# Adding the decoder and output-projection biases by ScalarE seeds in PSUM instead of K=1 matmuls, with the block loop unrolled

A Trainium2 kernel in raw Bass, reviewed for correctness before it was run.

## The reference

~~~python
import numpy as np
import jax
import jax.numpy as jnp
def _softmax(x, axis=-1):
    return jax.nn.softmax(x, axis=axis)
def _gelu(x):
    return jax.nn.gelu(x, approximate=True)
def _silu(x):
    return jax.nn.silu(x)
def _sigmoid(x):
    return jax.nn.sigmoid(x)
def _layernorm(x, axis=-1, eps=1e-05):
    m = jnp.mean(x, axis=axis, keepdims=True)
    v = jnp.var(x, axis=axis, keepdims=True)
    return (x - m) / jnp.sqrt(v + eps)
def _scatter_add(tgt, idx, src, axis=0):
    return tgt.at[idx].add(src)
def _segment_sum(src, seg, n):
    return jax.ops.segment_sum(src, seg, n)
kernel_name = 'mk_recurrent_d1_jaxref_r2_365b4e'
def setup_inputs(seed: int=0):
    np.random.seed(seed)
    _w = jnp.asarray
    def _L0_attn_setup():
        import jax, jax.numpy as jnp
        import numpy as np
        BATCH, SEQ, D_MODEL, D_STATE, TIMESCALE = (4, 1024, 512, 64, 2)
        EPS = 1e-06
        def _reference_tuple_inner(x, w_in, b_in, A, Bm, Cm, Dv, w_out, b_out, g_norm):
            B, L, D = x.shape
            S = A.shape[1]
            ts = TIMESCALE
            x_sub = x[:, ::ts] if ts > 1 else x
            x_sub = x_sub * jax.lax.rsqrt(jnp.mean(jnp.square(x_sub), axis=-1, keepdims=True) + EPS) * g_norm
            xz = jnp.einsum('bld,ed->ble', x_sub, w_in) + b_in
            x_proj, gate = jnp.split(xz, 2, axis=-1)
            c_sum = Cm.sum(axis=0)
            h0 = jnp.zeros((B, D, S), dtype=x.dtype)
            def step(h, xt):
                h = jnp.tanh(h * A + xt[:, :, None] * Bm)
                y = h @ c_sum + Dv * xt
                return (h, y)
            h_last, ys = jax.lax.scan(step, h0, jnp.swapaxes(x_proj, 0, 1))
            out = jnp.swapaxes(ys, 0, 1)
            out = out * jax.nn.silu(gate)
            out = jnp.einsum('bld,ed->ble', out, w_out) + b_out
            if ts > 1:
                out = jnp.repeat(out, ts, axis=1)[:, :L]
            return (out, h_last)
        key = jax.random.key(seed)
        ks = jax.random.split(key, 6)
        D, S = (D_MODEL, D_STATE)
        return {'x': jax.random.normal(ks[0], (BATCH, SEQ, D), dtype=jnp.float32), 'w_in': jax.random.normal(ks[1], (2 * D, D), dtype=jnp.float32) * 0.02, 'b_in': jnp.zeros((2 * D,), dtype=jnp.float32), 'A': jax.random.normal(ks[2], (D, S), dtype=jnp.float32) * 0.01, 'Bm': jax.random.normal(ks[3], (D, S), dtype=jnp.float32) * 0.01, 'Cm': jax.random.normal(ks[4], (D, S), dtype=jnp.float32) * 0.01, 'Dv': jnp.ones((D,), dtype=jnp.float32), 'w_out': jax.random.normal(ks[5], (D, D), dtype=jnp.float32) * 0.02, 'b_out': jnp.zeros((D,), dtype=jnp.float32), 'g_norm': jnp.ones((D,), dtype=jnp.float32)}
    _L0_attn_in = _L0_attn_setup()
    def _L0_ffn_setup():
        import jax, jax.numpy as jnp
        import numpy as np
        B, S, D, H, M, E, K = (8, 1024, 512, 1024, 64, 8, 2)
        EH = H // 2
        def _layernorm(x, g, b, eps=1e-05):
            mu = jnp.mean(x, axis=-1, keepdims=True)
            var = jnp.var(x, axis=-1, keepdims=True)
            return (x - mu) * jax.lax.rsqrt(var + eps) * g + b
        key = jax.random.key(seed)
        ks = jax.random.split(key, 16)
        sc = lambda *shape: 1.0 / np.sqrt(shape[0])
        return {'inputs_embeds': jax.random.normal(ks[0], (B, S, D), jnp.float32), 'W_enc': jax.random.normal(ks[1], (D, H), jnp.float32) * sc(D), 'b_enc': jnp.zeros((H,), jnp.float32), 'W_s2c': jax.random.normal(ks[2], (H, M), jnp.float32) * sc(H), 'b_s2c': jnp.zeros((M,), jnp.float32), 'Wr': jax.random.normal(ks[3], (M, E), jnp.float32) * sc(M), 'br': jnp.zeros((E,), jnp.float32), 'W1': jax.random.normal(ks[4], (E, M, EH), jnp.float32) * sc(M), 'b1': jnp.zeros((E, EH), jnp.float32), 'W2': jax.random.normal(ks[5], (E, EH, M), jnp.float32) * sc(EH), 'b2': jnp.zeros((E, M), jnp.float32), 'W_c2s': jax.random.normal(ks[6], (M, H), jnp.float32) * sc(M), 'b_c2s': jnp.zeros((H,), jnp.float32), 'W_dec': jax.random.normal(ks[7], (H, D), jnp.float32) * sc(H), 'b_dec': jnp.zeros((D,), jnp.float32), 'ln_g': jnp.ones((D,), jnp.float32), 'ln_b': jnp.zeros((D,), jnp.float32)}
    _L0_ffn_in = _L0_ffn_setup()
    _d = {'L0_attn_x': _L0_attn_in['x'], 'L0_attn_w_in': _L0_attn_in['w_in'], 'L0_attn_b_in': _L0_attn_in['b_in'], 'L0_attn_A': _L0_attn_in['A'], 'L0_attn_Bm': _L0_attn_in['Bm'], 'L0_attn_Cm': _L0_attn_in['Cm'], 'L0_attn_Dv': _L0_attn_in['Dv'], 'L0_attn_w_out': _L0_attn_in['w_out'], 'L0_attn_b_out': _L0_attn_in['b_out'], 'L0_attn_g_norm': _L0_attn_in['g_norm'], 'L0_ffn_W_enc': _L0_ffn_in['W_enc'], 'L0_ffn_b_enc': _L0_ffn_in['b_enc'], 'L0_ffn_W_s2c': _L0_ffn_in['W_s2c'], 'L0_ffn_b_s2c': _L0_ffn_in['b_s2c'], 'L0_ffn_Wr': _L0_ffn_in['Wr'], 'L0_ffn_br': _L0_ffn_in['br'], 'L0_ffn_W1': _L0_ffn_in['W1'], 'L0_ffn_b1': _L0_ffn_in['b1'], 'L0_ffn_W2': _L0_ffn_in['W2'], 'L0_ffn_b2': _L0_ffn_in['b2'], 'L0_ffn_W_c2s': _L0_ffn_in['W_c2s'], 'L0_ffn_b_c2s': _L0_ffn_in['b_c2s'], 'L0_ffn_W_dec': _L0_ffn_in['W_dec'], 'L0_ffn_b_dec': _L0_ffn_in['b_dec'], 'L0_ffn_ln_g': _L0_ffn_in['ln_g'], 'L0_ffn_ln_b': _L0_ffn_in['ln_b']}
    _x0 = _d['L0_attn_x']
    _d['L0_attn_x'] = jax.random.normal(jax.random.fold_in(jax.random.key(seed), 1), (4, 4096, 512), dtype=_x0.dtype)
    del _x0
    return _d
def reference(L0_attn_x, L0_attn_w_in, L0_attn_b_in, L0_attn_A, L0_attn_Bm, L0_attn_Cm, L0_attn_Dv, L0_attn_w_out, L0_attn_b_out, L0_attn_g_norm, L0_ffn_W_enc, L0_ffn_b_enc, L0_ffn_W_s2c, L0_ffn_b_s2c, L0_ffn_Wr, L0_ffn_br, L0_ffn_W1, L0_ffn_b1, L0_ffn_W2, L0_ffn_b2, L0_ffn_W_c2s, L0_ffn_b_c2s, L0_ffn_W_dec, L0_ffn_b_dec, L0_ffn_ln_g, L0_ffn_ln_b):
    def _L0_attn_ref(x, w_in, b_in, A, Bm, Cm, Dv, w_out, b_out, g_norm):
        import jax, jax.numpy as jnp
        import numpy as np
        BATCH, SEQ, D_MODEL, D_STATE, TIMESCALE = (4, 1024, 512, 64, 2)
        EPS = 1e-06
        def _reference_tuple_inner(x, w_in, b_in, A, Bm, Cm, Dv, w_out, b_out, g_norm):
            B, L, D = x.shape
            S = A.shape[1]
            ts = TIMESCALE
            x_sub = x[:, ::ts] if ts > 1 else x
            x_sub = x_sub * jax.lax.rsqrt(jnp.mean(jnp.square(x_sub), axis=-1, keepdims=True) + EPS) * g_norm
            xz = jnp.einsum('bld,ed->ble', x_sub, w_in) + b_in
            x_proj, gate = jnp.split(xz, 2, axis=-1)
            c_sum = Cm.sum(axis=0)
            h0 = jnp.zeros((B, D, S), dtype=x.dtype)
            def step(h, xt):
                h = jnp.tanh(h * A + xt[:, :, None] * Bm)
                y = h @ c_sum + Dv * xt
                return (h, y)
            h_last, ys = jax.lax.scan(step, h0, jnp.swapaxes(x_proj, 0, 1))
            out = jnp.swapaxes(ys, 0, 1)
            out = out * jax.nn.silu(gate)
            out = jnp.einsum('bld,ed->ble', out, w_out) + b_out
            if ts > 1:
                out = jnp.repeat(out, ts, axis=1)[:, :L]
            return (out, h_last)
        return _reference_tuple_inner(x, w_in, b_in, A, Bm, Cm, Dv, w_out, b_out, g_norm)[0]
    def _L0_ffn_ref(inputs_embeds, W_enc, b_enc, W_s2c, b_s2c, Wr, br, W1, b1, W2, b2, W_c2s, b_c2s, W_dec, b_dec, ln_g, ln_b):
        import jax, jax.numpy as jnp
        import numpy as np
        B, S, D, H, M, E, K = (8, 1024, 512, 1024, 64, 8, 2)
        EH = H // 2
        def _layernorm(x, g, b, eps=1e-05):
            mu = jnp.mean(x, axis=-1, keepdims=True)
            var = jnp.var(x, axis=-1, keepdims=True)
            return (x - mu) * jax.lax.rsqrt(var + eps) * g + b
        b, s, d = inputs_embeds.shape
        spikes_enc = jax.nn.sigmoid(inputs_embeds @ W_enc + b_enc)
        flat = spikes_enc.reshape(b * s, -1)
        cont = flat @ W_s2c + b_s2c
        probs = jax.nn.softmax(cont @ Wr + br, axis=-1)
        topk_w, topk_idx = jax.lax.top_k(probs, K)
        topk_w = topk_w / jnp.sum(topk_w, axis=-1, keepdims=True)
        gate = jnp.sum(jax.nn.one_hot(topk_idx, E, dtype=cont.dtype) * topk_w[..., None], axis=1)
        h = jax.nn.relu(jnp.einsum('tm,emh->eth', cont, W1) + b1[:, None, :])
        y = jnp.einsum('eth,ehm->etm', h, W2) + b2[:, None, :]
        expert_out = jnp.einsum('etm,te->tm', y, gate)
        spikes_moe = jax.nn.sigmoid(expert_out @ W_c2s + b_c2s)
        spikes_moe = spikes_moe.reshape(b, s, -1)
        decoded = spikes_moe @ W_dec + b_dec
        return _layernorm(decoded, ln_g, ln_b)
    x = L0_attn_x
    xn = _layernorm(x, axis=-1)
    s = _L0_attn_ref(xn, L0_attn_w_in, L0_attn_b_in, L0_attn_A, L0_attn_Bm, L0_attn_Cm, L0_attn_Dv, L0_attn_w_out, L0_attn_b_out, L0_attn_g_norm)
    g = _silu(_L0_ffn_ref(xn, L0_ffn_W_enc, L0_ffn_b_enc, L0_ffn_W_s2c, L0_ffn_b_s2c, L0_ffn_Wr, L0_ffn_br, L0_ffn_W1, L0_ffn_b1, L0_ffn_W2, L0_ffn_b2, L0_ffn_W_c2s, L0_ffn_b_c2s, L0_ffn_W_dec, L0_ffn_b_dec, L0_ffn_ln_g, L0_ffn_ln_b))
    x = x + s * g
    return x
_drawn_inputs = setup_inputs
def setup_inputs(seed=0):
    import zlib
    import numpy as np
    out = dict(_drawn_inputs(seed))
    spreads = {'L0_attn_b_in': (0.0, 0.69),
     'L0_attn_Dv': (1.0, 0.6),
     'L0_attn_b_out': (0.0, 0.1),
     'L0_attn_g_norm': (1.0, 0.6),
     'L0_ffn_b_enc': (0.0, 0.8),
     'L0_ffn_b_s2c': (0.0, 0.8),
     'L0_ffn_br': (0.0, 0.8),
     'L0_ffn_b1': (0.0, 0.8),
     'L0_ffn_b2': (0.0, 2.0),
     'L0_ffn_b_c2s': (0.0, 2.0),
     'L0_ffn_b_dec': (0.0, 0.532),
     'L0_ffn_ln_g': (1.0, 0.6),
     'L0_ffn_ln_b': (0.0, 0.8)}
    factors = {'L0_attn_A': 24.041,
     'L0_attn_Bm': 8.0,
     'L0_attn_Cm': 8.0,
     'L0_ffn_W_enc': 8.0,
     'L0_ffn_W_s2c': 7.544,
     'L0_ffn_Wr': 8.0,
     'L0_ffn_W1': 8.0,
     'L0_ffn_W2': 8.0,
     'L0_ffn_W_c2s': 8.0}
    for name, (base, spread) in spreads.items():
        noise = np.random.default_rng([zlib.crc32(name.encode()), seed]).standard_normal(out[name].shape)
        drawn = base * np.exp(spread * noise) if base else spread * noise
        out[name] = jnp.asarray(drawn.astype(out[name].dtype))
    for name, factor in factors.items():
        out[name] = (out[name] * factor).astype(out[name].dtype)
    return out
~~~

## The kernel before

This version passed the check below.

Parts that the change does not touch are left out, as marked.

~~~python
from contextlib import ExitStack
import numpy as np
import concourse.bass as bass
from concourse import mybir
F32 = mybir.dt.float32
ALU = mybir.AluOpType
ACT = mybir.ActivationFunctionType
AX = mybir.AxisListType
P = 128
B = 4
D = 512
S = 64
SP = 32
F = S // SP
STEPS = 32
QUAD = 4
NQ = STEPS // QUAD
CK = 4
RING = 8
KD = D // P
H = 1024
KH = H // P
M = 64
MA = M + 1
E = 8
EH = 512
T2 = 2 * P
NFILL = 34
LN_EPS = 1e-5
RMS_EPS = 1e-6
FILL_ENC, FILL_FIN, FILL_XT, FILL_WIN, FILL_CONTE, FILL_W1, FILL_C2S, FILL_DEC = 0, 4, 6, 8, 10, 14, 30, 33
SP_CHUNK = (-10, 0, 9, 10, 12, 12, 12, 12)
SP_X = -31
SP_STORE_SCRATCH = -17
SP_RESIDUAL = (36, 48)
SP_STORE_OUT = 55
POOL_PROJ_SCALE = -25
POOL_GATE_MUL = -3
POOL_DEC_SCALE = (32, 35)
POOL_DEC_SILU = (38, 40)
POOL_FIN_SKIP = 31
POOL_FIN_GATE = 36
POOL_FIN_ADD = (53, 59)
ACT_PROJ_NORM = -24.5
ACT_PROJ_EVAC = (-24.5, -23.5)
ACT_GATE_SIG = -4
ACT_SPIKES = (0.5, 2.5, 3.5, 4.5)
ACT_CONTT_COPY = 5.5
ACT_LOGITS_COPY = 6.5
ACT_ROUTE_SIG = 9.5
ACT_SCALE_CONT = (9.5, 10.5)
ACT_CONTET_COPY = (11.5, 11.5, 12.5, 12.5)
ACT_GATET_COPY = 12.5
ACT_RELU = (13.5, 13.5, 14.5, 14.5, 15.5, 15.5, 16.5, 16.5, 17.5, 17.5, 18.5, 19.5, 20, 20.5, 21.5, 21.5)
ACT_EO_COPY = 22.5
ACT_SPIKES_AGAIN = (23.5, 24.5, 25.5, 25.5)
ACT_DEC_SIG = (35.5, 39)
ACT_FIN_EVAC = 38
PE_Y = (5, 15, 18, 22, 29, 32, 34, 36)
PE_PROJ_TRANSPOSE = (-22, -21)
PE_PROJ_IN = (-20, -18)
PE_ENCODE = (2, 4, 4, 4)
PE_CONTROLLER = 6
PE_ROUTER = 8
PE_CONTET = (17, 17, 18, 18)
PE_GATET = 18
PE_EXPERTS = (19, 19, 19, 19, 19, 20, 22, 24, 28)
PE_TO_SPIKES = (31, 31, 31, 31)
PE_DECODE = (33, 33)
PE_FIN_TRANSPOSE = 39
PE_FIN_OUT = 41
DVE_PROJ_STATS = -25.5
DVE_PROJ_EVAC = (-21.25, -20.25)
DVE_ROUTE = (7.25, 7.5, 7.75, 7.75, 8, 8.25, 9, 9.75)
DVE_ROUTE_GATE = 10
DVE_DEC_STATS = (28.75, 31.75)
DVE_DEC_CENTRE = (30.75, 36.75)
DVE_DEC_NORM = (32.75, 37.75)
DVE_FIN_Y = 34.75
DVE_FIN_MUL = 40.5
DVE_PROJ_AGGR = -25.5
DVE_DEC_AGGR = (29.75, 33.75)
def build(nc, x, w_inT, b_in, A_T, B_T, Cm, Dv, w_outT, b_out, g_norm, W_enc, b_enc, W_s2c, b_s2c,
          Wr, br, W1, b1, W2, b2, W_c2s, b_c2s, W_dec, b_dec, ln_g, ln_b, out):
    NB = x.shape[1] // (2 * STEPS)
    LAST = NB - 1
    LT = NB * STEPS
    x_rows = x.rearrange("b (i m j q) d -> i j m b (q d)", m=NQ, j=QUAD, q=2)
    out_rows = out.rearrange("b (i m j q) d -> i j m b (q d)", m=NQ, j=QUAD, q=2)
    scratch = nc.dram_tensor("x_proj_scratch", (B, LT, D), F32, kind="Internal").ap()
    scratch_rows = scratch.rearrange("b (i m j) d -> i j m b d", m=NQ, j=QUAD)
    scratch_chunk = scratch.rearrange("b (i c t) d -> i c b (t d)", c=STEPS // CK, t=CK)
    with ExitStack() as ctx:
        def sb(name, shape):
            return ctx.enter_context(nc.sbuf_tensor(name, shape, F32))
        def pb(name, shape):
            return ctx.enter_context(nc.psum_tensor(name, shape, F32))
        def sem(name):
            return ctx.enter_context(nc.semaphore(name))
        w_in = sb("w_in", [P, KD, 2 * D])
        w_out = sb("w_out", [P, KD, D])
        w_enc = sb("w_enc", [P, KD, H])
        w_s2c = sb("w_s2c", [P, KH, M])
        w_r = sb("w_r", [P, E + M])
        w_1 = sb("w_1", [P, E, EH])
        w_2 = sb("w_2", [P, E * EH // P, M])
        w_c2s = sb("w_c2s", [P, H])
        w_dec = sb("w_dec", [P, KH, D])
        bt = sb("bt", [P, F, D])
        bias_rows = sb("bias_rows", [P, D])
        ones = sb("ones", [P, P])
        b_in_all = sb("b_in_all", [P, 2 * D])
        ln_g_all = sb("ln_g_all", [P, D])
        ln_b_all = sb("ln_b_all", [P, D])
        dv_all = sb("dv_all", [P, D])
        b_enc_col = sb("b_enc_col", [P, KH])
        b_c2s_col = sb("b_c2s_col", [P, KH])
        g_col = sb("g_col", [P, KD])
        cont_bias = sb("cont_bias", [P, 1])
        ident = sb("ident", [P, P])
        before = sb("before", [P, E, E])
        c_wide = sb("c_wide", [P, F, 2 * SP - 4])
        minus_half = sb("minus_half", [P, 2])
        minus_one = sb("minus_one", [P, 2])
        ln_eps = sb("ln_eps", [P, 2])
        rms_eps = sb("rms_eps", [P, 2])
        h = sb("h", [P, RING, F, D])
        xb = sb("xb", [P, 2, CK, D])
        u = sb("u", [P, 2, F, D])
        xbuf = sb("xbuf", [P, 2, D])
        xres = sb("xres", [P, D])
        xnT = sb("xnT", [P, 2, KD, 2, P])
        xp = sb("xp", [P, 2, D])
        gt = sb("gt", [P, 2, D])
        wide = sb("wide", [P, KH, T2])
        conte = sb("conte", [P, 2, E, MA])
        hT = sb("hT", [P, 2, 2 * T2])
# ... lines 138 to 151 left out
        d_r = sb("d_r", [P, 2])
        eoT = hT[:, 0, 0:T2]
        contT = hT[:, 1, 0:T2]
        gateT = w_1[96:96 + E, 0, 0:T2]
# ... lines 156 to 159 left out
        o = conte_flat[:, 0:D]
        oT = conte_flat[:, D:2 * D].rearrange("p (k t) -> p k t", k=KD)
        hidden = [hT[:, 0, :], hT[:, 1, :], conte_flat[:, 0:2 * T2], conte_flat[:, 2 * T2:4 * T2]]
        ps_A = pb("ps_A", [P, F, D])
        ps_z = pb("ps_z", [P, F, D])
        ps_y = pb("ps_y", [P, D])
        bank = [pb("bank0", [P, D]), pb("bank1", [P, D])]
        ps_acc = pb("ps_acc", [P, D])
        eo_acc = ps_acc[:, 0:T2]
# ... lines 169 to 185 left out
        acc_filled = sem("acc_filled")
        acc_drained = sem("acc_drained")
        u_ready = sem("u_ready")
        m_done = sem("m_done")
# ... lines 190 to 195 left out
        x_loaded = sem("x_loaded")
        scratch_stored = sem("scratch_stored")
        out_stored = sem("out_stored")
        p_stats_done = sem("p_stats_done")
        p_scale_steps = sem("p_scale_steps")
        p_normed = sem("p_normed")
        gate_sigmoid = sem("gate_sigmoid")
        sg_used = sem("sg_used")
        contT_ready = sem("contT_ready")
        contT_copied = sem("contT_copied")
        gateT_ready = sem("gateT_ready")
        gateT_copied = sem("gateT_copied")
        logits_ready = sem("logits_ready")
        logits_copied = sem("logits_copied")
        route_steps = sem("route_steps")
        weight_ready = sem("weight_ready")
        gate_ready = sem("gate_ready")
        conte_ready = sem("conte_ready")
        eo_ready = sem("eo_ready")
        eo_copied = sem("eo_copied")
        d_stats_done = sem("d_stats_done")
        d_scale_steps = sem("d_scale_steps")
        d_centred = sem("d_centred")
        g_sigmoid = sem("g_sigmoid")
        t1_ready = sem("t1_ready")
        o_ready = sem("o_ready")
        g_times_s = sem("g_times_s")
        tile_ready = sem("tile_ready")
        residual_loaded = sem("residual_loaded")
        n_loads = [0]
        def fill_number(blk, k):
            if isinstance(blk, int) and blk == 0:
                return 4 + k - (2 if k >= FILL_XT else 0)
            if isinstance(blk, int) and blk == LAST:
                return NFILL * blk + 2 + k - (4 if k >= FILL_CONTE else 0)
            return NFILL * blk + 2 + k
        def fill_count(n_or_blk, k):
            if isinstance(n_or_blk, int):
                return fill_number(n_or_blk, k) // 2 + 1
            return (NFILL // 2) * n_or_blk + (2 + k) // 2 + 1
        def proj_fill(blk, k):
            if isinstance(blk, int) and blk == 0:
                return None, (k - FILL_XT if k < FILL_WIN else 2 + k - FILL_WIN)
            return blk - 1, k
        def fin_fill(blk, k):
            if isinstance(blk, int) and blk == LAST:
                return None, NFILL * (LAST + 1) - 2 + k - FILL_FIN
            return blk + 1, k
        def count_of(at):
            body, k = at
            return k // 2 + 1 if body is None else fill_count(body, k)
        def wait_filled(eng, at):
            eng.wait_ge(bank_filled[at[1] % 2], count_of(at))
        def wait_drained(eng, at):
            eng.wait_ge(bank_drained[at[1] % 2], count_of(at))
        def wait_free(eng, at):
            if at[0] is None and at[1] < 2:
                return
            eng.wait_ge(bank_drained[at[1] % 2], count_of(at) - 1)
        def filled(ins, at):
            ins.then_inc(bank_filled[at[1] % 2], 1)
        def drained(ins, at):
            ins.then_inc(bank_drained[at[1] % 2], 1)
        dec_out = [bank[1], ps_acc]
        def wait_dec_filled(eng, blk, q):
            if q == 0:
                wait_filled(eng, (blk, FILL_DEC))
            else:
                eng.wait_ge(acc_filled, 2 * blk + 2)
        def wait_dec_drained(eng, blk, q):
            if q == 0:
                wait_drained(eng, (blk, FILL_DEC))
            else:
                eng.wait_ge(acc_drained, 2 * blk + 2)
        C2S_FILL = [FILL_C2S, FILL_C2S + 1, None, FILL_C2S + 2]
        def sg_number(blk, tile):
            if tile is None:
                return 0 if isinstance(blk, int) and blk == 0 else 3 * blk - 2
            if isinstance(blk, int) and blk == LAST:
                return 3 * blk + 1 + tile
            return 3 * blk + 2 + tile
        block = ctx.enter_context(nc.Block())
        def run_bodies(eng, steps, between, parts=1):
            def body(blk, par):
                for n in range(STEPS * parts):
                    slot = n / parts
                    steps(blk, slot)
                    if not is_first(blk):
                        between(blk - 1, 1 - par, slot + STEPS)
                    between(blk, par, slot)
                    if not is_last(blk):
                        between(blk + 1, 1 - par, slot - STEPS)
            body(0, 0)
            with eng.Fori(0, (LAST - 1) // 2) as pair:
                body(2 * pair + 1, 1)
                body(2 * pair + 2, 0)
            body(LAST, LAST % 2)
            for n in range(STEPS * parts):
                between(LAST, LAST % 2, STEPS + n / parts)
        def is_first(blk):
            return isinstance(blk, int) and blk == 0
        def is_last(blk):
            return isinstance(blk, int) and blk == LAST
        @block.sync
        def _(sp):
            def load(dst, src):
                sp.dma_start(dst, src).then_inc(weights_loaded, 16)
                n_loads[0] += 1
            def load_x(blk):
                if not is_first(blk):
                    for q in range(2):
                        wait_drained(sp, proj_fill(0 if isinstance(blk, int) and blk == 1 else blk - 1, FILL_XT + q))
                for j in range(QUAD):
                    sp.dma_start(xbuf[32 * j:32 * j + 32, :, :].rearrange("p q d -> p (q d)"),
                                 x_rows[blk, j]).then_inc(x_loaded, 16)
            def load_residual(blk, q):
                if not (is_first(blk) and q == 0):
                    sp.wait_ge(tile_ready, 1 + 2 * blk + q)
                for j in range(QUAD):
# ... lines 315 to 321 left out
            def load_chunk(blk, c):
                if not (is_first(blk) and c < 2):
                    sp.wait_ge(u_ready, STEPS * blk + CK * (c - 1))
                if c == 0:
                    sp.wait_ge(scratch_stored, 16 * QUAD * (blk + 1))
                for b in range(B):
                    sp.dma_start(xb[SP * b:SP * b + SP, c % 2, :, :].rearrange("p t d -> p (t d)"),
                                 scratch_chunk[blk, c, b].partition_broadcast(SP)
                                 ).then_inc(chunk_loaded[c % 2], 16)
            def store_out(blk):
                sp.wait_ge(tile_ready, 1 + 2 * blk + 2)
                for j in range(QUAD):
                    sp.dma_start(out_rows[blk, j],
                                 g[32 * j:32 * j + 32, :, :].rearrange("p q d -> p (q d)")
                                 ).then_inc(out_stored, 16)
            load_x(0)
            load(g_col[:, :], g_norm)
            load(w_in[:, :, :], w_inT.rearrange("(k p) n -> p k n", p=P))
            load(b_in_all[:, :], b_in.partition_broadcast(P))
            for b in range(B):
                load(h[SP * b:SP * b + SP, 0, :, :], A_T.rearrange("(f s) d -> s f d", f=F))
                load(bt[SP * b:SP * b + SP, :, :], B_T.rearrange("(f s) d -> s f d", f=F))
            load(h[:, 1, 0, 0:KD * S].rearrange("p (k s) -> p k s", k=KD), Cm.rearrange("(k p) s -> p k s", p=P))
            load(w_enc[:, :, :], W_enc.rearrange("(k p) n -> p k n", p=P))
            load(b_enc_col[:, :], b_enc)
            load(w_s2c[:, :, :], W_s2c.rearrange("(k p) n -> p k n", p=P))
            load(bias_rows[0:1, :], b_dec.partition_broadcast(1))
            load(bias_rows[32:33, :], b_out.partition_broadcast(1))
            for q in range(2):
                load(br_row[:, (E + M) * q:(E + M) * q + E], br.partition_broadcast(1))
            load(cont_bias[0:M, :], b_s2c)
            for half in range(2):
                load(w_r[M * half:M * half + M, 0:E], Wr)
            load(w_1[0:M, :, :], W1.rearrange("e m h -> m e h"))
            load(w_1[M:MA, :, :].rearrange("p e h -> p (e h)"), b1.rearrange("e h -> (e h)").partition_broadcast(1))
            load(w_2[:, :, :], W2.rearrange("e (t p) m -> p (e t) m", p=P))
            load(bias_2, b2)
            for half in range(2):
                load(w_c2s[M * half:M * half + M, :], W_c2s)
            load(b_c2s_col[:, :], b_c2s)
            load(w_dec[:, :, :], W_dec.rearrange("(k p) n -> p k n", p=P))
            load(w_out[:, :, :], w_outT.rearrange("(k p) n -> p k n", p=P))
            load(ln_g_all[:, :], ln_g.partition_broadcast(P))
            load(ln_b_all[:, :], ln_b.partition_broadcast(P))
            load(dv_all[:, :], Dv.partition_broadcast(P))
            store_scratch(0, 0)
            load_chunk(0, 0)
            def between(blk, par, slot):
# ... lines 370 to 384 left out
        ALL_LOADED = 16 * n_loads[0]
        @block.gpsimd
        def _(pool):
# ... lines 388 to 398 left out
            def step(blk, slot):
                tau = int(slot)
                c = tau // CK
                if tau % CK == 0:
                    pool.wait_ge(chunk_loaded[c % 2], 16 * B * (4 * blk + c // 2 + 1))
                if not (is_first(blk) and tau < 2):
                    pool.wait_ge(z_ready, 2 * STEPS * blk + 2 * tau - 2)
                xt = xb[:, c % 2, tau % CK, :].unsqueeze(1).to_broadcast([P, F, D])
# ... lines 407 to 448 left out
            def fin_add(blk, q):
                if q == 0:
                    pool.wait_ge(g_times_s, blk + 1)
                else:
                    wait_drained(pool, fin_fill(blk, FILL_FIN + 1))
                pool.wait_ge(residual_loaded, 16 * QUAD * (2 * blk + q + 1))
                pool.tensor_tensor(g[:, q, :], g[:, q, :], xres[:, :], ALU.add).then_inc(tile_ready, 1)
# ... lines 456 to 477 left out
        def _(act):
            def tanh(blk, slot):
                tau = int(slot)
                f = int(F * (slot - tau))
                act.wait_ge(z_ready, 2 * STEPS * blk + 2 * tau + f + 1)
                if f == 0 and tau % QUAD == 0 and not (is_first(blk) and tau < RING):
                    act.wait_ge(y_done, NQ * blk + tau // QUAD - 1)
                act.activation(h[:, tau % RING, f, :], ps_z[:, f, :], ACT.Tanh).then_inc(h_ready, 1)
# ... lines 486 to 490 left out
            def proj_evac(blk, par, q):
                at = proj_fill(blk, FILL_XT + q)
                wait_filled(act, at)
                drained(act.activation(xnT[:, par, :, q, :],
                                       bank[q][:, :].rearrange("p (k t) -> p k t", k=KD), ACT.Copy), at)
            def gate_sig(blk, par):
                wait_drained(act, proj_fill(blk, FILL_WIN + 1))
# ... lines 498 to 506 left out
            def spikes(blk, k):
                at = (blk, FILL_ENC + k)
                wait_filled(act, at)
                drained(sigmoids(bank[k % 2], k, b_enc_col), at)
            def spikes_again(blk, k):
                if C2S_FILL[k] is None:
                    act.wait_ge(acc_filled, 2 * blk + 1)
                    sigmoids(ps_acc, k, b_c2s_col).then_inc(acc_drained, 1)
                else:
                    at = (blk, C2S_FILL[k])
                    wait_filled(act, at)
                    drained(sigmoids(bank[at[1] % 2], k, b_c2s_col), at)
            def contT_copy(blk):
                act.wait_ge(contT_ready, blk + 1)
                act.activation(contT, contT_acc, ACT.Identity, bias=cont_bias[:, :]).then_inc(contT_copied, 1)
            def logits_copy(blk):
                act.wait_ge(logits_ready, blk + 1)
                act.activation(logit[:, :, :], logit_acc, ACT.Copy).then_inc(logits_copied, 1)
            def route_sig(blk):
                act.wait_ge(route_steps, 8 * blk + 8)
                act.activation(weight, margin, ACT.Sigmoid).then_inc(weight_ready, 1)
            def scale_cont(blk, q):
                if q == 0:
                    act.wait_ge(gate_ready, blk + 1)
                    if not is_first(blk):
                        wait_filled(act, fin_fill(blk - 1, FILL_FIN + 1))
                act.activation(conte[:, q, :, M], gate[:, q, :], ACT.Copy)
                for e in range(E):
                    ins = act.activation(conte[:, q, e, 0:M], cont_acc[:, q, :], ACT.Copy,
                                         scale=gate[:, q, e:e + 1])
                ins.then_inc(conte_ready, 1)
            def gateT_copy(blk):
                act.wait_ge(gateT_ready, blk + 1)
                act.activation(gateT, gateT_acc, ACT.Copy).then_inc(gateT_copied, 1)
            def conteT_copy(blk, k):
                at = (blk, FILL_CONTE + k)
                wait_filled(act, at)
                drained(act.activation(conteT[:, 2 * k:2 * k + 2, :],
                                       bank[k % 2][0:MA, :].rearrange("p (e t) -> p e t", e=2), ACT.Copy), at)
            def relu(blk, n):
                at = (blk, FILL_W1 + n)
                wait_filled(act, at)
                drained(act.activation(hidden[n % 4], bank[n % 2][:, :], ACT.Relu), at)
            def eo_copy(blk):
                act.wait_ge(eo_ready, blk + 1)
                act.activation(eoT, eo_acc, ACT.Copy).then_inc(eo_copied, 1)
            def dec_sig(blk, q):
                wait_dec_drained(act, blk, q)
                act.wait_ge(sg_used, sg_number(blk, q))
                act.activation(sg[:, :], g[:, q, :], ACT.Sigmoid).then_inc(g_sigmoid, 1)
            def fin_evac(blk):
                at = fin_fill(blk, FILL_FIN)
                wait_filled(act, at)
                drained(act.activation(oT, bank[0][:, :].rearrange("p (k t) -> p k t", k=KD), ACT.Copy), at)
            act.wait_ge(weights_loaded, ALL_LOADED)
            act.wait_ge(pool_made, 8)
            for half in range(2):
                rows = slice(M * half, M * half + M)
                act.activation(w_r[rows, E:E + M], ident[rows, rows], ACT.Copy)
            act.activation(ps_A[:, 0, :], h[:, 0, 0, :], ACT.Copy)
            act.activation(ps_A[:, 1, :], h[:, 0, 1, :], ACT.Copy).then_inc(ready, 1)
            proj_norm(0)
            proj_evac(0, 0, 0)
            proj_evac(0, 0, 1)
            gate_sig(0, 0)
            def between(blk, par, slot):
                if slot == ACT_PROJ_NORM:
# ... lines 574 to 584 left out
                if slot == ACT_LOGITS_COPY:
                    logits_copy(blk)
                if slot == ACT_ROUTE_SIG:
                    route_sig(blk)
                for q in range(2):
                    if slot == ACT_SCALE_CONT[q]:
                        scale_cont(blk, q)
                for k in range(4):
                    if slot == ACT_CONTET_COPY[k]:
                        conteT_copy(blk, k)
                if slot == ACT_GATET_COPY:
                    gateT_copy(blk)
                for n in range(16):
                    if slot == ACT_RELU[n]:
                        relu(blk, n)
                if slot == ACT_EO_COPY:
                    eo_copy(blk)
                for k in range(4):
                    if slot == ACT_SPIKES_AGAIN[k]:
                        spikes_again(blk, k)
                for q in range(2):
                    if slot == ACT_DEC_SIG[q]:
                        dec_sig(blk, q)
                if slot == ACT_FIN_EVAC:
                    fin_evac(blk)
            run_bodies(act, tanh, between, parts=F)
        @block.tensor
        def _(pe):
            def y(blk, k):
                pe.wait_ge(h_ready, 2 * STEPS * blk + 2 * QUAD * (k + 1))
                if k == 0 and not is_first(blk):
                    pe.wait_ge(y_taken, blk)
                for f in range(F):
                    for j in range(QUAD):
                        ins = pe.matmul(ps_y[32 * j:32 * j + 32, :],
                                        c_wide[:, f, SP - 4 - 4 * k:2 * SP - 4 - 4 * k],
                                        h[:, (QUAD * k + j) % RING, f, :],
                                        start=(k == 0 and f == 0), stop=(k == NQ - 1 and f == F - 1))
                ins.then_inc(y_done, 1)
            def proj_transpose(blk, q):
                at = proj_fill(blk, FILL_XT + q)
                pe.wait_ge(p_normed, 2 * blk + q + 1)
                wait_free(pe, at)
                for k in range(KD):
                    ins = pe.transpose(bank[q][:, P * k:P * k + P], xbuf[:, q, P * k:P * k + P], ident[:, :])
                filled(ins, at)
            def proj_in(blk, par, half):
                at = proj_fill(blk, FILL_WIN + half)
                wait_drained(pe, proj_fill(blk, FILL_XT))
                wait_free(pe, at)
                for k in range(KD):
                    ins = pe.matmul(bank[half][:, :], xnT[:, par, k, 0, :], w_in[:, k, D * half:D * half + D],
                                    start=(k == 0), stop=(k == KD - 1))
                filled(ins, at)
            def encode(blk, par, n):
                at = (blk, FILL_ENC + n)
                if n == 0:
                    wait_drained(pe, proj_fill(blk, FILL_XT))
                    wait_drained(pe, proj_fill(blk, FILL_XT + 1))
                wait_free(pe, at)
                for half in range(2):
                    m = 2 * n + half
                    for k in range(KD):
                        ins = pe.matmul(bank[n % 2][:, T2 * half:T2 * half + T2], w_enc[:, k, P * m:P * m + P],
                                        xnT[:, par, k, :, :], start=(k == 0), stop=(k == KD - 1))
                filled(ins, at)
            def controller(blk):
                wait_drained(pe, (blk, FILL_ENC + 2))
                wait_drained(pe, (blk, FILL_ENC + 3))
                if not is_first(blk):
                    wait_dec_drained(pe, blk - 1, 1)
                pe.matmul(ps_acc[:, T2:T2 + 2 * (E + M)], ones[96:97, :], br_row, start=True, stop=True)
                for k in range(KH):
                    half = k % 2
                    ins = pe.matmul(contT_acc[M * half:M * half + M, :], w_s2c[:, k, :], wide[:, k, :],
                                    start=False, stop=(k >= KH - 2), skip_group_check=True)
                ins.then_inc(contT_ready, 1)
            def router(blk):
                pe.wait_ge(contT_copied, blk + 1)
                for q in range(2):
                    tokens = contT[:, P * q:P * q + P]
                    ins = pe.matmul(routed[:, q, :], tokens, w_r[:, :], start=False, stop=True,
                                    skip_group_check=True)
                ins.then_inc(logits_ready, 1)
            def gateT_transpose(blk):
# ... lines 670 to 673 left out
            def conteT_transpose(blk, n):
# ... lines 675 to 677 left out
                for e in range(2):
                    for q in range(2):
                        c0 = T2 * e + P * q
                        ins = pe.transpose(bank[n % 2][0:MA, c0:c0 + P], conte[:, q, 2 * n + e, :], ident[:, :])
                filled(ins, at)
            def expert_up(blk, n):
# ... lines 684 to 688 left out
                for half in range(2):
                    t = 2 * (n % 2) + half
                    ins = pe.matmul(bank[n % 2][:, T2 * half:T2 * half + T2], w_1[0:MA, e, P * t:P * t + P],
                                    conteT[:, e, :], start=True, stop=True)
                filled(ins, at)
            def expert_down(blk, n):
                if n == 0:
                    pe.wait_ge(gateT_copied, blk + 1)
                    pe.matmul(eo_acc[0:M, :], bias_2, gateT, start=True, stop=False)
                wait_drained(pe, (blk, FILL_W1 + n))
                for half in range(2):
                    t = 2 * (n % 2) + half
                    ins = pe.matmul(eo_acc[M * half:M * half + M, :], w_2[:, 4 * (n // 2) + t, :],
                                    hidden[n % 4][:, T2 * half:T2 * half + T2],
                                    start=(n == 0 and half == 1), stop=(n == 15))
                if n == 15:
                    ins.then_inc(eo_ready, 1)
            def experts(blk, p):
                if p < 8:
                    expert_up(blk, 2 * p)
                    expert_up(blk, 2 * p + 1)
                if p > 0:
                    expert_down(blk, 2 * p - 2)
                    expert_down(blk, 2 * p - 1)
            def to_spikes(blk, n):
                if n == 0:
                    pe.wait_ge(eo_copied, blk + 1)
                at = None if C2S_FILL[n] is None else (blk, C2S_FILL[n])
                if at:
                    wait_free(pe, at)
                dst = bank[at[1] % 2] if at else ps_acc
                for half in range(2):
                    m = 2 * n + half
                    ins = pe.matmul(dst[:, T2 * half:T2 * half + T2], w_c2s[:, P * m:P * m + P],
                                    eoT, start=True, stop=True)
                if at:
                    filled(ins, at)
                else:
                    ins.then_inc(acc_filled, 1)
            def decode(blk, q):
                if q == 0:
                    wait_free(pe, (blk, FILL_DEC))
                else:
                    pe.wait_ge(acc_drained, 2 * blk + 1)
                dst = dec_out[q]
                pe.matmul(dst[:, :], ones[0:1, :], bias_rows[0:1, :], start=True, stop=False)
                for k in range(KH):
                    if q == 0 and k % 2 == 0:
                        if C2S_FILL[k // 2] is None:
                            pe.wait_ge(acc_drained, 2 * blk + 1)
                        else:
                            wait_drained(pe, (blk, C2S_FILL[k // 2]))
                    ins = pe.matmul(dst[:, :], wide[:, k, P * q:P * q + P], w_dec[:, k, :],
                                    start=False, stop=(k == KH - 1))
                if q == 0:
                    filled(ins, (blk, FILL_DEC))
                else:
                    ins.then_inc(acc_filled, 1)
            def fin_transpose(blk):
                at = fin_fill(blk, FILL_FIN)
                pe.wait_ge(o_ready, blk + 1)
                wait_free(pe, at)
                for k in range(KD):
                    ins = pe.transpose(bank[0][:, P * k:P * k + P], o[:, P * k:P * k + P], ident[:, :])
                filled(ins, at)
            def fin_out(blk):
                at = fin_fill(blk, FILL_FIN + 1)
                wait_drained(pe, fin_fill(blk, FILL_FIN))
                wait_free(pe, at)
                pe.matmul(bank[1][:, :], ones[32:33, :], bias_rows[32:33, :], start=True, stop=False)
                for k in range(KD):
                    ins = pe.matmul(bank[1][:, :], oT[:, k, :], w_out[:, k, :], start=False, stop=(k == KD - 1))
                filled(ins, at)
            pe.wait_ge(weights_loaded, ALL_LOADED)
            pe.wait_ge(consts_made, 1)
            pe.wait_ge(pool_made, 8)
            cm = h[:, 1, 0, 0:KD * S].rearrange("p (k s) -> p k s", k=KD)
            for f in range(F):
                for b in range(B):
                    for k in range(KD):
                        ins = pe.matmul(ps_acc[SP * b:SP * b + SP, f:f + 1], cm[:, k, SP * f:SP * f + SP],
                                        ones[:, 0:1], start=(k == 0), stop=(k == KD - 1))
            ins.then_inc(c_summed, 1)
            proj_transpose(0, 0)
            proj_transpose(0, 1)
            pe.wait_ge(ready, 2)
            proj_in(0, 0, 0)
            proj_in(0, 0, 1)
            def between(blk, par, slot):
                for k in range(NQ):
                    if slot == PE_Y[k]:
                        y(blk, k)
# ... lines 781 to 813 left out
        def _(dve):
            def step(blk, slot):
# ... lines 816 to 819 left out
                if part < F:
                    if not (is_first(blk) and tau == 0):
                        dve.wait_ge(h_ready, t2 - 1 + f)
                    dve.tensor_tensor(ps_z[:, f, :], h[:, (tau - 1) % RING, f, :], ps_A[:, f, :],
                                      ALU.mult).then_inc(m_done, 1)
                else:
                    if f == 0:
                        dve.wait_ge(u_ready, STEPS * blk + tau + 1)
# ... lines 828 to 839 left out
            def proj_evac(blk, par, half):
                at = proj_fill(blk, FILL_WIN + half)
                wait_filled(dve, at)
                dve.wait_ge(p_scale_steps, 8 * blk + 8)
                dst = (xp, gt)[half]
                drained(dve.scalar_tensor_tensor(out=dst[:, par, :], in0=bank[half][:, :], scalar=p_rr[:, 0:1],
                                                 in1=b_in_all[:, D * half:D * half + D],
                                                 op0=ALU.mult, op1=ALU.add), at)
# ... lines 848 to 850 left out
            def route(blk, n):
                if n == 0:
                    dve.wait_ge(logits_copied, blk + 1)
                    for q in range(2):
                        dve.tensor_tensor(atleast[:, q], others[:, q], own[:, q], ALU.is_ge)
                        ins = dve.tensor_tensor(over[:, q], others[:, q], own[:, q], ALU.is_gt)
                else:
                    dve.wait_ge(route_steps, 8 * blk + n)
                if n == 1:
# ... lines 860 to 878 left out
            def dec_stats(blk, q):
                wait_dec_filled(dve, blk, q)
                dve.bn_stats(d_st[:, q, :], dec_out[q][:, :]).then_inc(d_stats_done, 1)
            def dec_aggr(blk, q):
                dve.wait_ge(d_stats_done, 2 * (2 * blk + q) + 1)
                dve.sem_inc(stats_settled, 1)
                dve.bn_aggr(d_mv[:, q, :], d_st[:, q, :]).then_inc(d_stats_done, 1)
            def dec_centre(blk, q):
                v = dec_out[q][:, :]
                dve.wait_ge(d_stats_done, 2 * (2 * blk + q) + 2)
                dve.scalar_tensor_tensor(out=v, in0=v, scalar=d_mv[:, q, 0:1], in1=ln_g_all[:, :],
                                         op0=ALU.subtract, op1=ALU.mult).then_inc(d_centred, 1)
            def dec_norm(blk, q):
# ... lines 892 to 895 left out
                dve.wait_ge(d_centred, t + 1)
                ins = dve.scalar_tensor_tensor(out=g[:, q, :], in0=dec_out[q][:, :], scalar=d_r[:, q:q + 1],
                                               in1=ln_b_all[:, :], op0=ALU.mult, op1=ALU.add)
                if q == 0:
                    drained(ins, (blk, FILL_DEC))
                else:
                    ins.then_inc(acc_drained, 1)
            def fin_y(blk):
                dve.wait_ge(t1_ready, blk + 1)
                dve.wait_ge(y_done, NQ * (blk + 1))
                dve.tensor_tensor(o, ps_y[:, :], o, ALU.add).then_inc(y_taken, 1)
            def fin_mul(blk):
                at = fin_fill(blk, FILL_FIN + 1)
                wait_filled(dve, at)
                dve.wait_ge(sg_used, sg_number(blk, 1) + 1)
                dve.tensor_tensor(g[:, 0, :], bank[1][:, :], g[:, 0, :], ALU.mult).then_inc(g_times_s, 1)
                drained(dve.tensor_tensor(g[:, 1, :], bank[1][:, :], g[:, 1, :], ALU.mult), at)
            dve.sem_inc(tile_ready, 1)
            dve.sem_inc(out_stored, 1)
            dve.memset(ones[:, :], 1.0)
            dve.memset(c_wide[:, :, :], 0.0)
            dve.memset(h[:, RING - 1, :, :], 0.0)
# ... lines 918 to 924 left out
            dve.wait_ge(c_summed, 1)
            for k in range(KD):
                dve.tensor_scalar(w_in[:, k, :], w_in[:, k, :], g_col[:, k:k + 1], None, ALU.mult)
            for b in range(B):
# ... lines 929 to 962 left out
_PRE = "L0_attn_"
_FFN = "L0_ffn_"
_ORDER = [_PRE + n for n in ("x", "w_in", "b_in", "A", "Bm", "Cm", "Dv", "w_out", "b_out", "g_norm")] + \
         [_FFN + n for n in ("W_enc", "b_enc", "W_s2c", "b_s2c", "Wr", "br", "W1", "b1", "W2", "b2",
                             "W_c2s", "b_c2s", "W_dec", "b_dec", "ln_g", "ln_b")]
_TRANSPOSED = {_PRE + "w_in", _PRE + "A", _PRE + "Bm", _PRE + "w_out"}
_COLUMNS = {_PRE + "g_norm", _FFN + "b_enc", _FFN + "b_c2s", _FFN + "b_s2c"}
# ... lines 970 to 975 left out
def kernel(**inputs):
    import concourse.bacc as _bacc
    from concourse.bass_utils import run_bass_kernel_spmd as _run
    nc = _bacc.Bacc("TRN2", target_bir_lowering=False, num_devices=1)
    arrays, args = {}, []
    for name in _ORDER:
        a = lay_out(name, np.asarray(inputs[name]))
        arrays[f"in_{name}"] = a
        args.append(nc.dram_tensor(f"in_{name}", a.shape, mybir.dt.from_np(a.dtype), kind="ExternalInput").ap())
    out = nc.dram_tensor("out_0", inputs[_ORDER[0]].shape, F32, kind="ExternalOutput").ap()
# ... lines 986 to 989 left out
~~~

## The change

The bias rows of the decoder and of the output projection were added by one-row matmuls that opened each accumulation group. The new version has ScalarE copy a broadcast bias tile into the PSUM bank ahead of time, and the real matmuls accumulate onto it with `start=False`. So that the written-bits are set over the whole bank at that moment, `encode` and `to_spikes` now raise `start` only on the first half of a bank. The block loop becomes a Python loop, so every block number is a plain integer.

~~~diff
--- before.py
+++ after.py
@@ -55,8 +55,9 @@
 ACT_EO_COPY = 22.5
 ACT_SPIKES_AGAIN = (23.5, 24.5, 25.5, 25.5)
 ACT_DEC_SIG = (35.5, 39)
 ACT_FIN_EVAC = 38
+ACT_OUT_SEED = 36.5
 PE_Y = (5, 15, 18, 22, 29, 32, 34, 36)
 PE_PROJ_TRANSPOSE = (-22, -21)
 PE_PROJ_IN = (-20, -18)
 PE_ENCODE = (2, 4, 4, 4)
@@ -106,9 +107,10 @@
         w_2 = sb("w_2", [P, E * EH // P, M])
         w_c2s = sb("w_c2s", [P, H])
         w_dec = sb("w_dec", [P, KH, D])
         bt = sb("bt", [P, F, D])
-        bias_rows = sb("bias_rows", [P, D])
+        b_dec_all = sb("b_dec_all", [P, D])
+        b_out_all = sb("b_out_all", [P, D])
         ones = sb("ones", [P, P])
         b_in_all = sb("b_in_all", [P, 2 * D])
         ln_g_all = sb("ln_g_all", [P, D])
         ln_b_all = sb("ln_b_all", [P, D])
@@ -212,8 +214,10 @@
         gate_ready = sem("gate_ready")
         conte_ready = sem("conte_ready")
         eo_ready = sem("eo_ready")
         eo_copied = sem("eo_copied")
+        dec_seeded = sem("dec_seeded")
+        out_seeded = sem("out_seeded")
         d_stats_done = sem("d_stats_done")
         d_scale_steps = sem("d_scale_steps")
         d_centred = sem("d_centred")
         g_sigmoid = sem("g_sigmoid")
@@ -285,11 +289,10 @@
                     between(blk, par, slot)
                     if not is_last(blk):
                         between(blk + 1, 1 - par, slot - STEPS)
             body(0, 0)
-            with eng.Fori(0, (LAST - 1) // 2) as pair:
-                body(2 * pair + 1, 1)
-                body(2 * pair + 2, 0)
+            for blk in range(1, LAST):
+                body(blk, blk % 2)
             body(LAST, LAST % 2)
             for n in range(STEPS * parts):
                 between(LAST, LAST % 2, STEPS + n / parts)
         def is_first(blk):
@@ -344,10 +347,10 @@
             load(h[:, 1, 0, 0:KD * S].rearrange("p (k s) -> p k s", k=KD), Cm.rearrange("(k p) s -> p k s", p=P))
             load(w_enc[:, :, :], W_enc.rearrange("(k p) n -> p k n", p=P))
             load(b_enc_col[:, :], b_enc)
             load(w_s2c[:, :, :], W_s2c.rearrange("(k p) n -> p k n", p=P))
-            load(bias_rows[0:1, :], b_dec.partition_broadcast(1))
-            load(bias_rows[32:33, :], b_out.partition_broadcast(1))
+            load(b_dec_all[:, :], b_dec.partition_broadcast(P))
+            load(b_out_all[:, :], b_out.partition_broadcast(P))
             for q in range(2):
                 load(br_row[:, (E + M) * q:(E + M) * q + E], br.partition_broadcast(1))
             load(cont_bias[0:M, :], b_s2c)
             for half in range(2):
@@ -549,8 +552,13 @@
                 drained(act.activation(hidden[n % 4], bank[n % 2][:, :], ACT.Relu), at)
             def eo_copy(blk):
                 act.wait_ge(eo_ready, blk + 1)
                 act.activation(eoT, eo_acc, ACT.Copy).then_inc(eo_copied, 1)
+            def dec_seed(blk, q):
+                act.activation(dec_out[q][:, :], b_dec_all[:, :], ACT.Copy).then_inc(dec_seeded, 1)
+            def out_seed(blk):
+                wait_free(act, fin_fill(blk, FILL_FIN + 1))
+                act.activation(bank[1][:, :], b_out_all[:, :], ACT.Copy).then_inc(out_seeded, 1)
             def dec_sig(blk, q):
                 wait_dec_drained(act, blk, q)
                 act.wait_ge(sg_used, sg_number(blk, q))
                 act.activation(sg[:, :], g[:, q, :], ACT.Sigmoid).then_inc(g_sigmoid, 1)
@@ -601,11 +609,15 @@
                     eo_copy(blk)
                 for k in range(4):
                     if slot == ACT_SPIKES_AGAIN[k]:
                         spikes_again(blk, k)
+                        if k in (1, 2):
+                            dec_seed(blk, k - 1)
                 for q in range(2):
                     if slot == ACT_DEC_SIG[q]:
                         dec_sig(blk, q)
+                if slot == ACT_OUT_SEED:
+                    out_seed(blk)
                 if slot == ACT_FIN_EVAC:
                     fin_evac(blk)
             run_bodies(act, tanh, between, parts=F)
         @block.tensor
@@ -645,9 +657,10 @@
                 for half in range(2):
                     m = 2 * n + half
                     for k in range(KD):
                         ins = pe.matmul(bank[n % 2][:, T2 * half:T2 * half + T2], w_enc[:, k, P * m:P * m + P],
-                                        xnT[:, par, k, :, :], start=(k == 0), stop=(k == KD - 1))
+                                        xnT[:, par, k, :, :], start=(k == 0 and half == 0), stop=(k == KD - 1),
+                                        skip_group_check=True)
                 filled(ins, at)
             def controller(blk):
                 wait_drained(pe, (blk, FILL_ENC + 2))
                 wait_drained(pe, (blk, FILL_ENC + 3))
@@ -719,28 +732,24 @@
                 dst = bank[at[1] % 2] if at else ps_acc
                 for half in range(2):
                     m = 2 * n + half
                     ins = pe.matmul(dst[:, T2 * half:T2 * half + T2], w_c2s[:, P * m:P * m + P],
-                                    eoT, start=True, stop=True)
+                                    eoT, start=(half == 0), stop=True, skip_group_check=True)
                 if at:
                     filled(ins, at)
                 else:
                     ins.then_inc(acc_filled, 1)
             def decode(blk, q):
-                if q == 0:
-                    wait_free(pe, (blk, FILL_DEC))
-                else:
-                    pe.wait_ge(acc_drained, 2 * blk + 1)
+                pe.wait_ge(dec_seeded, 2 * blk + q + 1)
                 dst = dec_out[q]
-                pe.matmul(dst[:, :], ones[0:1, :], bias_rows[0:1, :], start=True, stop=False)
                 for k in range(KH):
                     if q == 0 and k % 2 == 0:
                         if C2S_FILL[k // 2] is None:
                             pe.wait_ge(acc_drained, 2 * blk + 1)
                         else:
                             wait_drained(pe, (blk, C2S_FILL[k // 2]))
                     ins = pe.matmul(dst[:, :], wide[:, k, P * q:P * q + P], w_dec[:, k, :],
-                                    start=False, stop=(k == KH - 1))
+                                    start=False, stop=(k == KH - 1), skip_group_check=True)
                 if q == 0:
                     filled(ins, (blk, FILL_DEC))
                 else:
                     ins.then_inc(acc_filled, 1)
@@ -753,12 +762,12 @@
                 filled(ins, at)
             def fin_out(blk):
                 at = fin_fill(blk, FILL_FIN + 1)
                 wait_drained(pe, fin_fill(blk, FILL_FIN))
-                wait_free(pe, at)
-                pe.matmul(bank[1][:, :], ones[32:33, :], bias_rows[32:33, :], start=True, stop=False)
+                pe.wait_ge(out_seeded, blk + 1)
                 for k in range(KD):
-                    ins = pe.matmul(bank[1][:, :], oT[:, k, :], w_out[:, k, :], start=False, stop=(k == KD - 1))
+                    ins = pe.matmul(bank[1][:, :], oT[:, k, :], w_out[:, k, :], start=False, stop=(k == KD - 1),
+                                    skip_group_check=True)
                 filled(ins, at)
             pe.wait_ge(weights_loaded, ALL_LOADED)
             pe.wait_ge(consts_made, 1)
             pe.wait_ge(pool_made, 8)
~~~

## The check

The check is the build for the chip, then a run in the instruction-level simulator with its race detector on. The run must end, and the outputs must be finite and agree with the reference within bounds. The ways it can end:

A. it passes
B. a data race: two accesses to the same memory (SBUF, PSUM or DRAM) that nothing orders, a PSUM bank conflict among them
C. a semaphore race: a wait that different increments can meet, or an increment or clear that is not ordered with a wait and can change what the wait sees
D. deadlock or hang: instructions wait on each other for ever, whether the build finds the cycle, the simulator stops, or the run times out
E. NaN or inf turns up in an output or on the way
F. wrong values: finite, but they differ from the reference by more than the check allows
G. a read of memory that was never written or still holds another tile's data, or an access out of bounds
H. the build refuses the kernel: no space, an operand or instruction that the hardware rules do not allow, or a check of the builder such as low-precision accumulation
I. the chip stops the program with an error

## The review, before the run

**Written-bits under the seeds.** A ScalarE write neither sets nor clears these bits (the Trainium skill, "PSUM — Partial Sum Buffer"). A seed is therefore kept only where an earlier matmul left the bit set.
- Decode q=0 uses `bank[1]`. The last matmuls there are `to_spikes` n=1 (fill 31). Half 0 starts, and half 1 finds clear bits, overwrites and sets them, so all 512 columns are set.
- Decode q=1 uses `ps_acc`. `to_spikes` n=2 covers both halves in the same way.
- `fin_out` uses `bank[1]`. The last writer is `encode` n=3 of the next block, with `start=(k == 0 and half == 0)`, so all columns are set. For LAST it is decode q=0, which leaves the bits set.

The values are right if the order holds.

**dec_seed.** It follows `spikes_again` k=1 and k=2 in ACT program order, so each bank has just been read by the same engine. `dec_seeded` rises by two per block in the order q=0, q=1, against `2 * blk + q + 1`. Nothing else uses `bank[1]` between fill 31 and fill 33. The dropped `acc_drained` wait of q=1 still occurs inside q=0's loop. Safe.

**out_seed, the place that deserves the least trust.** It calls `wait_free(act, fin_fill(blk, FILL_FIN + 1))`, where `fin_fill` gives `(blk + 1, 5)`. For blk = 0:
- `fill_number(1, 5)` = 34 + 2 + 5 = 41, so the count is 21 and the wait is `bank_drained[1] >= 20`.
- Odd fills before 41 are 1, 3, …, 39, which is twenty. Number 39 is `(1, FILL_ENC + 3)`.
- Decode's fill 35 makes the 18th drain and `spikes(1, 1)` the 19th. The 20th comes only from `spikes(1, 3)`, which is also on ACT.

ACT's program order decides the outcome. `ACT_OUT_SEED = 36.5`, and `ACT_SPIKES[3] = 4.5` in the next block is the same point, 36.5 − 32. In `run_bodies`, each slot calls `between(blk - 1, 1 - par, slot + STEPS)` before `between(blk, par, slot)`. In body 1 at slot 4.5, ACT therefore meets `out_seed(0)` first and `spikes(1, 3)` after it.

ACT waits for 20 with the count at 19, and the instruction that would supply the missing increment is behind the wait in its own queue. No other engine drains that fill. `fin_mul` drains fill 41, which itself needs the seed.

The old code did not have this cycle because PE made this wait in `fin_out`, while ACT went on to `spikes`. With ACT stopped, `h_ready` stops, and then DVE, Pool, PE and SP stop. LAST alone would be fine, since its predecessor in the bank is drained by DVE in `dec_norm`, but the run never gets there.

**Loop unrolling.** With integer blocks, `fill_number(0, k)` for k ≥ 6 equals the general formula. `proj_fill(1, k)` gives `(0, k)`, and LAST keeps its own correction. The counts agree with the old register form.

**Space.** `bias_rows` (2 KiB per partition) becomes two tiles, a net 2 KiB more. The visible tiles sum to about 203,000 bytes before the change. `g`, `sg` and small tiles add roughly 7,000. The total is near the limit of about 208 KiB but probably under it. A left-out use of `bias_rows` (for `br_row`, say) would also stop the build, but nothing shown suggests one.

**Races and hardware rules.** A ScalarE fp32 write to PSUM is legal. PE waits on `dec_seeded` and `out_seeded` before touching the seeded banks, and DVE still waits on the fills. `skip_group_check=True` covers the groups without a start.

**Initialisation and numerics.** Both bias tiles are loaded on all 128 partitions under `ALL_LOADED`, which ACT awaits. The fp32 sum begins with the bias, as before.

Chances: A 4%, B 3%, C 1%, D 81%, E 1%, F 2%, G 1%, H 6%, I 1%.

Forecast: D

## The result

The version failed with a data race.

~~~text
RaceCondition: Single-core race (core 0)
WRITE(bank1) without proper synchronization with prior op READ(bank1) which is Activation instruction #117, but this WRITE is only synchronized with Activation instructions through #112.
Prior Instruction I-11701 : ACT Activation wait:S[bank1_filled]>=17 out=[dt.float32@wide_set+512:[[2048, 128], [1, 256]]] in=[dt.float32@bank1_set:[[512, 128], [1, 256]], dt.float32@b_c2s_col_set+2:[[8, 128], [1, 1]], 1, 0] func=ActivationFunctionType.Sigmoid 
Current Instruction I-11703 : ACT Activation out=[dt.float32@bank1_set:[[512, 128], [1, 512]]] in=[dt.float32@b_dec_all_set:[[512, 128], [1, 512]], 0, 1, 0] func=ActivationFunctionType.Copy  update:S[dec_seeded]++1
~~~

## The repair

A later version passed the same check. Against the failing version:

~~~diff
--- before.py
+++ after.py
@@ -50,19 +50,20 @@
 ACT_ROUTE_SIG = 9.5
 ACT_SCALE_CONT = (9.5, 10.5)
 ACT_CONTET_COPY = (11.5, 11.5, 12.5, 12.5)
 ACT_GATET_COPY = 12.5
 ACT_RELU = (13.5, 13.5, 14.5, 14.5, 15.5, 15.5, 16.5, 16.5, 17.5, 17.5, 18.5, 19.5, 20, 20.5, 21.5, 21.5)
 ACT_EO_COPY = 22.5
 ACT_SPIKES_AGAIN = (23.5, 24.5, 25.5, 25.5)
 ACT_DEC_SIG = (35.5, 39)
 ACT_FIN_EVAC = 38
-ACT_OUT_SEED = 36.5
+ACT_OUT_SEED = 37
+ACT_DEC_SEED = (25, 26)
 PE_Y = (5, 15, 18, 22, 29, 32, 34, 36)
 PE_PROJ_TRANSPOSE = (-22, -21)
 PE_PROJ_IN = (-20, -18)
 PE_ENCODE = (2, 4, 4, 4)
 PE_CONTROLLER = 6
 PE_ROUTER = 8
 PE_CONTET = (17, 17, 18, 18)
 PE_GATET = 18
 PE_EXPERTS = (19, 19, 19, 19, 19, 20, 22, 24, 28)
@@ -548,18 +549,22 @@
                                        bank[k % 2][0:MA, :].rearrange("p (e t) -> p e t", e=2), ACT.Copy), at)
             def relu(blk, n):
                 at = (blk, FILL_W1 + n)
                 wait_filled(act, at)
                 drained(act.activation(hidden[n % 4], bank[n % 2][:, :], ACT.Relu), at)
             def eo_copy(blk):
                 act.wait_ge(eo_ready, blk + 1)
                 act.activation(eoT, eo_acc, ACT.Copy).then_inc(eo_copied, 1)
             def dec_seed(blk, q):
+                if q == 0:
+                    wait_drained(act, (blk, C2S_FILL[1]))
+                else:
+                    act.wait_ge(acc_drained, 2 * blk + 1)
                 act.activation(dec_out[q][:, :], b_dec_all[:, :], ACT.Copy).then_inc(dec_seeded, 1)
             def out_seed(blk):
                 wait_free(act, fin_fill(blk, FILL_FIN + 1))
                 act.activation(bank[1][:, :], b_out_all[:, :], ACT.Copy).then_inc(out_seeded, 1)
             def dec_sig(blk, q):
                 wait_dec_drained(act, blk, q)
                 act.wait_ge(sg_used, sg_number(blk, q))
                 act.activation(sg[:, :], g[:, q, :], ACT.Sigmoid).then_inc(g_sigmoid, 1)
             def fin_evac(blk):
@@ -604,20 +609,21 @@
                     gateT_copy(blk)
                 for n in range(16):
                     if slot == ACT_RELU[n]:
                         relu(blk, n)
                 if slot == ACT_EO_COPY:
                     eo_copy(blk)
                 for k in range(4):
                     if slot == ACT_SPIKES_AGAIN[k]:
                         spikes_again(blk, k)
-                        if k in (1, 2):
-                            dec_seed(blk, k - 1)
+                for q in range(2):
+                    if slot == ACT_DEC_SEED[q]:
+                        dec_seed(blk, q)
                 for q in range(2):
                     if slot == ACT_DEC_SIG[q]:
                         dec_sig(blk, q)
                 if slot == ACT_OUT_SEED:
                     out_seed(blk)
                 if slot == ACT_FIN_EVAC:
                     fin_evac(blk)
             run_bodies(act, tanh, between, parts=F)
         @block.tensor
~~~

## Which parts matter

Each of these was run through the same check:

- only the part of the repair at lines 59 to 59 (from `ACT_OUT_SEED = 36.5`) of the failing version: failed with a data race, as before
- only the part of the repair at lines 557 to 557 (from `act.activation(dec_out[q][:, :], b_dec_all[:, :], ACT.Copy).then_inc(d`) of the failing version: deadlocked ("DeadlockException: Deadlock detected! / simulate(): machine quiescent with 26 timeline(s) still parked — deadlock: /   core 0 I-11780: parked on SemWait { wait: SyncWait { sync_type: semaphore, id: 108, ant_name: Some("bank1_drained"), wait_mode: sem_ge_imm, wait_value: Some(20), wait_reg: None }, receive_overhead_ns: 8 }")
- the repair without its part at lines 557 to 557 (from `act.activation(dec_out[q][:, :], b_dec_all[:, :], ACT.Copy).then_inc(d`) of the failing version: failed with a data race, as before
- the repair without its part at lines 613 to 614 (from `if k in (1, 2):`) of the failing version: passed the check

## Why

**The race.** The two instructions in the report are `spikes_again(0, 1)` and `dec_seed(0, 0)`, both on ScalarE.

The prior one waits for `S[bank1_filled]>=17`. For `C2S_FILL[1]`, fill 31, `fill_number(0, 31)` = 4 + 31 − 2 = 33 and the count is 33 // 2 + 1 = 17. Block 1 would wait for 34, so this is block 0.

It reads columns 0 to 255 of `bank1` and writes `wide` at offset 512, which is the first sigmoid half for k = 1. The current instruction is the `ACT.Copy` of `b_dec_all` into all 512 columns of `bank1`.

At slot 24.5 the changed `between` runs `spikes_again(blk, k)` and then `dec_seed(blk, k - 1)` at once. `dec_seed` contains no wait, so nothing tells ScalarE that its own earlier read has completed. The detector says so: the read is Activation instruction #117, and the write is synchronized only through #112. ScalarE's queue order alone did not count as ordering here.

The old code had the order. PE opened the bank with the bias matmul behind `wait_free(pe, (blk, FILL_DEC))`, which for block 0 is `bank_drained[1] >= 17`. The change deleted that wait on PE and gave the new first writer none. `out_seed` did keep its `wait_free`.

The q = 1 seed has the same shape: `spikes_again` k = 2 reads `ps_acc`, then the seed overwrites it with no wait. The tool stopped earlier, so no run shows a report for it.

**What removes it.** The added lines in `dec_seed` make ACT wait for its own drains: `wait_drained(act, (blk, C2S_FILL[1]))`, again 17 for block 0, and `act.wait_ge(acc_drained, 2 * blk + 1)`. These increments come with the sigmoids themselves, so this is a real ordering and not a silenced check. The repair without this part still races.

**A second fault behind it.** With only those waits added, the run deadlocked on `bank1_drained` with `wait_value: Some(20)`. That is the value `out_seed(0)` needs.

In ACT's code order, body 1 at slot 4.5 first calls `between` for block 0 at 36.5, which is `out_seed(0)`, and then `between` for block 1 at 4.5, which is `spikes(1, 3)`. The waiter stands first; the holder of the twentieth drain stands behind it in the same queue.

`ACT_OUT_SEED = 37` moves the seed to slot 5 of body 1, after `spikes(1, 3)`. That edit alone left the race in place. The failing version carries both faults, and the race comes first, in block 0.

**What does not matter.** `ACT_DEC_SEED = (25, 26)` and the moved call are not needed. The repair without the part at `if k in (1, 2):` passed, with the seed still called directly after `spikes_again`. The later slots may shorten the stall; that is not run.

The unrolled loop, the wider bias tiles and the changed `start` flags all stand in the passing version.

**Not settled.** Whether the q = 1 wait is needed on its own was not run.

## On a chip

The evidence does not settle whether the race does harm on a chip: the Trainium skill ("ScalarE: Activation LUTs") states that back-to-back ACTIVATEs overlap by about 93 ns, but nothing shown measures a ScalarE write to PSUM overtaking that engine's own earlier read. The circular wait behind it rests only on the code's counts and queue order, so it should hang a chip as well (not run).

## The review in hindsight

The review forecast D, and the run failed with B. The step that went wrong is in the `dec_seed` paragraph: "It follows `spikes_again` k=1 and k=2 in ACT program order, so each bank has just been read by the same engine", closed with "Safe." It assumed that program order on one engine orders a write after that engine's own read, and then checked only PE and DVE against the seeds.

Two places in the printed code do not rely on queue order alone. `dec_norm` has DVE wait on `d_centred`, which DVE itself raises in `dec_centre`, before it reads the same bank. `out_seed` has ACT wait, for every block but LAST, on a drain that ACT raises. `dec_seed` is the one seed with no wait, and the diff removes `wait_free(pe, (blk, FILL_DEC))` without handing it to the new first writer.

The circular wait was real. The review's count of 20, and the order of `out_seed(0)` before `spikes(1, 3)`, were borne out by the run with only the new waits. It was the second fault, in body 1 at slot 4.5, while the race lies in block 0 at slot 24.5. After finding the cycle, the review did not ask what the detector would meet earlier.

## What to carry to other kernels

When the first write into a PSUM bank moves to another engine, carry over the wait that guarded the old first write, even if the previous reader is now on the same engine; here the race detector did not accept queue order for it. Then check that the wait is placed after the instruction that meets it in that engine's own queue, since an engine that waits for its own later increment deadlocks. After finding one fault, look for an earlier one: here the race hid the deadlock.
